# A change to a kernel

A Trainium2 kernel in raw Bass. Each change is traced through the code before it is run; then its result is given, and at the end why.

## The inputs

From the reference program:

~~~python
kernel_name = 'mk_cond_resid_d1_seqx_r2_a332c3'
_drawn_inputs = setup_inputs
def setup_inputs(seed: int=0):
    np.random.seed(seed)
    _w = jnp.asarray
    def _rec_inputs():
        import jax
        import jax.numpy as jnp
        _rk = jax.random.key(seed)
        x = -0.000125 + 0.9999 * jax.random.normal(jax.random.fold_in(_rk, 1), (32, 128, 512), jnp.float32)
        _lenS = 128 - jax.random.randint(jax.random.fold_in(_rk, 7), (32,), 0, max(1, 128 // 4) + 1, jnp.int32)
        _lenS2 = 128 - jax.random.randint(jax.random.fold_in(_rk, 8), (32,), 0, max(1, 128 // 4) + 1, jnp.int32)
        cond_1024 = -0.00493535 + 1.00056 * jax.random.normal(jax.random.fold_in(_rk, 11), (32, 512), jnp.float32)
        return (x, cond_1024)
    x, cond_1024 = _rec_inputs()
    def _L0_cond_setup():
        import jax, jax.numpy as jnp
        import numpy as np
        import math
        D = 512
        H = 512
        key = jax.random.key(seed)
        k1, k2, k3, k4 = jax.random.split(key, 4)
        x = jax.random.normal(k1, (64, 256, D), dtype=jnp.float32)
        h0 = jax.random.normal(k2, (64, H), dtype=jnp.float32)
        Wx = jax.random.normal(k3, (D, 4 * H), dtype=jnp.float32) / math.sqrt(D)
        Wh = jax.random.normal(k4, (H, 4 * H), dtype=jnp.float32) / math.sqrt(H)
        b = jnp.zeros((4 * H,), dtype=jnp.float32)
        return {'x': x, 'h0': h0, 'Wx': Wx, 'Wh': Wh, 'b': b}
    _L0_cond_all = _L0_cond_setup()
    _L0_cond_in = {k: v for k, v in _L0_cond_all.items() if k in ('Wx', 'Wh', 'b')}
    del _L0_cond_all
    return {'x': x, 'cond_1024': cond_1024, 'L0_cond_Wx': _L0_cond_in['Wx'], 'L0_cond_Wh': _L0_cond_in['Wh'], 'L0_cond_b': _L0_cond_in['b']}
def setup_inputs(seed=0):
    import zlib
    import numpy as np
    out = dict(_drawn_inputs(seed))
    spreads = {'L0_cond_b': (0.0, 0.1)}
    factors = {'cond_1024': 3.314}
    for name, (base, spread) in spreads.items():
        noise = np.random.default_rng([zlib.crc32(name.encode()), seed]).standard_normal(out[name].shape)
        drawn = base * np.exp(spread * noise) if base else spread * noise
        out[name] = jnp.asarray(drawn.astype(out[name].dtype))
    for name, factor in factors.items():
        out[name] = (out[name] * factor).astype(out[name].dtype)
    return out
~~~

## The kernel

This version passes the check below. Parts that the changes do not touch are left out, as marked.

~~~python
import concourse.bass as bass
from concourse import mybir
from contextlib import ExitStack
def lstm_residual_kernel(nc: bass.Bass, x0: bass.AP, xT: bass.AP, h0T: bass.AP, wx: bass.AP, wh: bass.AP,
                         bias: bass.AP, out: bass.AP):
    fp32 = mybir.dt.float32
    fp16 = mybir.dt.float16
    i32 = mybir.dt.int32
    ALU = mybir.AluOpType
    ACT = mybir.ActivationFunctionType
    AX = mybir.AxisListType
    RMAX = bass.bass_isa.ReduceOp.max
    P, KC, NF, B = x0.shape
    XC = KC * B
    T = NF + xT.shape[1]
    NS = P // B
    G = bias.shape[1] // NS
    HS = G // 4
    C = 2
    U = 6
    YS = 6
    H2 = G // 2
    TS = 24
    Q0 = TS // C
    LOOP0 = 5
    LOOP1 = 20
    XB = XC // 2
    SW = 4 * C * XB
    TW = KC // 2 * NS * H2
    AHEAD = 5
    N32 = 6
    NX32 = 7
    NA = 24
    W = NS * G
    XM = 8
    NX = T // XM
    NXA = NA // XM
    PIECE = 1024
    NP = KC * W // PIECE
    XU = 3 * KC
    X_DUE = [XU * (t + AHEAD + 1) for t in range(N32)]
    X_DUE += [X_DUE[-1] + 1042 * (t - N32 + 1) // 100 for t in range(N32, TS - 4)]
    X_DUE += [X_DUE[-1] + 7, XU * TS]
    OPEN = 24
    ZC = 64
    halves = [slice(0, HS // 2), slice(HS // 2, HS)]
    TINY = 2.0 ** -48
    EXPONENT = 0x7F800000
    W_ROOM = [2.0 ** -12, 2.0 ** -14 * W]
    X_ROOM = 2.0 ** -14 * XM * XC
    with ExitStack() as ctx:
        def sb(name, shape, dt=fp32):
            return ctx.enter_context(nc.sbuf_tensor(name, shape, dt))
        def sem(name):
            return ctx.enter_context(nc.semaphore(name))
        w32 = [sb(f"w{n}_32", [P, KC * W]) for n in "xh"]
        w_hi = [sb(f"w{n}_hi", [P, KC * W], fp16) for n in "xh"]
        w_lo = [sb(f"w{n}_lo", [P, KC * W], fp16) for n in "xh"]
# ... lines 59 to 62 left out
        bias_raw = sb("bias_raw", [P, G])
# ... lines 64 to 75 left out
        w_magn = [sb(f"w{n}_magn", [P, KC]) for n in "xh"]
        x_magn = sb("x_magn", [P, NX])
        most = sb("most", [P, 4])
        most_all = sb("most_all", [P, 4])
        pow2 = sb("pow2", [P, 4])
        scl = sb("scl", [P, 24])
        warm = sb("warm", [P, 1])
        z = [ctx.enter_context(nc.psum_tensor(f"z{i}", [P, G], fp32)) for i in range(U)]
        spare = ctx.enter_context(nc.psum_tensor("spare", [P, G], fp32))
        bias_row = w_lo[0][0:1, 0:2 * W].bitcast(fp32)
        ones = y[0:1, 0, 0:B]
        x_by_kc = x_all[:, 0:NF * XC].rearrange("p (k t b) -> p k t b", k=KC, t=NF)
        w_scale = [scl[:, 0:1], scl[:, 1:2]]
        inv_w = [scl[:, 2:3], scl[:, 3:4]]
        s_both, x_scale, h_scale, z_unscale, h_unscale = (
            [scl[:, 6 + 5 * r + i:7 + 5 * r + i] for r in range(2)] for i in range(5))
        x_and_h_scale = [scl[:, 7 + 5 * r:9 + 5 * r] for r in range(2)]
        x_share, h_share = scl[:, 4:5], scl[:, 5:6]
        h0_loaded = sem("h0_loaded")
        bias_loaded = sem("bias_loaded")
        w_loaded = [[sem(f"w{n}_loaded{kc}") for kc in range(KC)] for n in "xh"]
        wx_first = sem("wx_first")
        x_first = [sem(f"x_first{i}") for i in range(2)]
        ones_set = sem("ones_set")
        bias_whole = sem("bias_whole")
        bias_spread = sem("bias_spread")
        x_loaded = [sem(f"x_loaded{n}") for n in range(NX)]
        stored = [sem(f"stored{i}") for i in range(YS // C)]
        zeros_set = sem("zeros_set")
        c_zeroed = sem("c_zeroed")
        opened = sem("opened")
        o_seeded = sem("o_seeded")
# ... lines 108 to 145 left out
        wh_magn_ready = sem("wh_magn_ready")
        x_magn_ready = sem("x_magn_ready")
        most_ready = sem("most_ready")
        all_ready = sem("all_ready")
        scalar_done = sem("scalar_done")
        w_scale_ready = sem("w_scale_ready")
        scales_ready = sem("scales_ready")
        w_hi_ready = [sem("wx_hi_ready"), sem("wh_hi_ready")]
        w_lo_ready = [sem("wx_lo_ready"), sem("wh_lo_ready")]
        xa_hi = w32[0][:, 0:3 * SW // 2].bitcast(fp16)
        xa_lo = w32[0][:, 3 * SW // 2:3 * SW].bitcast(fp16)
        sums = w32[0][:, 3 * SW:3 * SW + SW // 2]
        ev = w32[0][:, 2 * W:2 * W + H2]
        e7 = w32[0][:, 2 * W + H2:2 * W + 2 * H2]
        bias_d = w32[0][:, 2 * W + 2 * H2:2 * W + 3 * H2]
        bias_o = x_abs[:, :].bitcast(fp32)
        t16 = w32[1][:, :].bitcast(fp16)
        t_hi = [t16[:, i * TW:(i + 1) * TW] for i in range(4)]
        t_lo = [t16[:, (4 + i) * TW:(5 + i) * TW] for i in range(4)]
        def wx_block(row, part, piece):
            first = (2 * row + piece) * W
            return w32[0][:, first:first + W].rearrange("p (j c) -> p j c", j=NS)[:, :, part * H2:(part + 1) * H2]
        def split_count(t):
            return 1 + (t - NX32 + 1) // C
        block = ctx.enter_context(nc.Block())
        @block.sync
        def _(sp):
            def load_x(n):
                first = max(n * XM, NF)
                sp.dma_start(x_all[:, first * XC:(n + 1) * XM * XC],
                             xT[:, first - NF:(n + 1) * XM - NF, :]).then_inc(x_loaded[n], 16)
            def store(it, u):
                sp.wait_ge(y_ready, it * U + u + C)
                sp.dma_start(out[:, bass.ds(it * U + u, C), :],
                             y[:, u:u + C, :]).then_inc(stored[u // C], 16)
            sp.dma_start(bias_row, bias).then_inc(bias_loaded, 16)
            sp.dma_start(x_by_kc[:, 0, :, :], x0[:, 0, :, :]).then_inc(x_first[0], 16)
            first_kc, loaded_kc = (v.rearrange("p (j c) -> p j c", j=NS) for v in (wx[:, 0, :], w32[0][:, 0:W]))
            sp.dma_start(loaded_kc[:, :, 0:H2], first_kc[:, :, 0:H2]).then_inc(wx_first, 16)
            sp.dma_start(loaded_kc[:, :, H2:G], first_kc[:, :, H2:G]).then_inc(w_loaded[0][0], 16)
            sp.dma_start(x_by_kc[:, 1:KC, :, :], x0[:, 1:KC, :, :]).then_inc(x_first[1], 16)
            for n in range(2):
                for kc in range(1 - n, KC):
                    sp.dma_start(w32[n][:, kc * W:(kc + 1) * W], (wx, wh)[n][:, kc, :]).then_inc(w_loaded[n][kc], 16)
                if n == 0:
                    sp.dma_start(hT[:, :], h0T).then_inc(h0_loaded, 16)
            for n in range(NX):
                load_x(n)
            with sp.Fori(1, T // U + 1) as it:
                for u in range(0, U, C):
                    store(it - 1, u)
            for u in range(0, T % U, C):
                store(T // U, u)
            for i in range(YS // C):
                sp.wait_ge(stored[i], 16 * (T // U + (1 if i * C < T % U else 0)))
        @block.tensor
        def _(pe):
            def product_kc(u, stationary, moving, cols, kc, last):
                for j in range(NS):
                    mm = pe.matmul(z[u][j * B:(j + 1) * B, :], stationary[:, cols + kc * B:cols + (kc + 1) * B],
                                   moving[:, kc * W + j * G:kc * W + (j + 1) * G], start=False,
                                   stop=last and kc == KC - 1, skip_group_check=True)
                return mm
            def product(u, stationary, moving, cols, last):
                for kc in range(KC):
                    mm = product_kc(u, stationary, moving, cols, kc, last)
                return mm
            def x32_kc(t, u, kc):
                first = (kc * NF + t) * B if t < NF else t * XC + kc * B
                for j in range(NS):
                    mm = pe.matmul(z[u][j * B:(j + 1) * B, :], x_all[:, first:first + B],
                                   w32[0][:, kc * W + j * G:kc * W + (j + 1) * G], start=False, stop=False,
                                   skip_group_check=True)
                return mm
            def x_part(t, u, first=0, count=XU):
                if first == 0:
                    pe.wait_ge(seeded, t + 1)
                    pe.wait_ge(xs_lo, split_count(t))
                for i in range(first, first + count):
                    if i < KC:
                        product_kc(u, x_hi, w_hi[0], u * XC, i, False)
                    elif i < 2 * KC:
                        product_kc(u, x_lo, w_hi[0], u * XC, i - KC, False)
                    else:
                        if t == NX32:
                            pe.wait_ge(w_lo_ready[0], NP // KC * (i - 2 * KC + 1))
                        product_kc(u, x_hi, w_lo[0], u * XC, i - 2 * KC, False)
            def h_part(t, u, k):
                for half in range(2):
                    pe.wait_ge(hi_ready, 2 * (t - N32) + half + 1)
                    if half == 0 and k is not None:
                        pe.wait_ge(c22_added, k)
                    for w in (w_hi[1], w_lo[1]):
                        for kc in (2 * half, 2 * half + 1):
                            product_kc(u, hT_hi, w, 0, kc, False)
                pe.wait_ge(lo_ready, t - N32 + 1)
                product(u, hT_lo, w_hi[1], 0, True).then_inc(z_done, 1)
            def block_product(u, part, first, b_hi, b_lo, begin=0, end=6):
                for n in range(begin, end):
                    a, b = ((xa_hi, b_hi), (xa_hi, b_lo), (xa_lo, b_hi))[n // 2]
                    i = n % 2
                    for j in range(NS):
                        mm = pe.matmul(z[u][j * B:(j + 1) * B, part * H2:(part + 1) * H2],
                                       a[:, first + i * B:first + (i + 1) * B], b(i, j), start=False, stop=True,
                                       skip_group_check=True)
                return mm
            def wx_of(tile, row, part):
                def at(i, j):
                    first = (2 * row + i) * W + j * G + part * H2
                    return tile[:, first:first + H2]
                return at
            def t_of(tile):
                return lambda i, j: tile[:, (i * NS + j) * H2:(i * NS + j + 1) * H2]
            b11, b21, b22 = ([wx_of(w[0], row, part) for w in (w_hi, w_lo)]
                             for row, part in ((0, 0), (1, 0), (1, 1)))
            t1, t2, t3, t4 = ([t_of(t_hi[i]), t_of(t_lo[i])] for i in range(4))
            def even_block(k, u, begin=True, go_on=True):
                n, o = (u // C + 2) % 3, (u // C + 1) % 3
                if begin:
# ... lines 265 to 267 left out
                if go_on:
# ... lines 269 to 271 left out
                    block_product(2 * o + 1, 1, o * SW + 4 * XB, *t1).then_inc(p5_done, 1)
            def odd_block(k, u, begin=True, go_on=True):
                n, o = (u // C + 2) % 3, (u // C + 1) % 3
                if begin:
# ... lines 276 to 281 left out
                    block_product(2 * o, 1, o * SW + 7 * XB, *b22).then_inc(p3_done, 1)
            pe.wait_ge(zeros_set, 1)
            for i in range(U):
                for j in range(NS):
                    mm = pe.matmul(z[i][j * B:(j + 1) * B, :], zeros[:, 0:B], zeros[:, 0:G], start=True, stop=True)
                mm.then_inc(opened, 1)
            pe.wait_ge(ones_set, 1)
            pe.wait_ge(bias_loaded, 16)
            for j in range(NS):
                mm = pe.matmul(z[U - 1][j * B:(j + 1) * B, :], ones, bias_row[:, j * G:(j + 1) * G], start=True,
                               stop=True)
            mm.then_inc(bias_whole, 1)
            for k in range(OPEN):
                for j in range(NS):
                    pe.matmul(spare[j * B:(j + 1) * B, 0:ZC], zeros[:, 0:B], zeros[:, 0:ZC], start=True, stop=True)
            pe.wait_ge(x_first[0], 16)
            for part in range(2):
                pe.wait_ge((wx_first, w_loaded[0][0])[part], 16)
                for t in range(AHEAD):
                    if part == 0:
# ... lines 302 to 307 left out
            for kc in range(1, KC):
                pe.wait_ge(w_loaded[0][kc], 16)
                for t in range(AHEAD):
                    x32_kc(t, t, kc)
# ... lines 312 to 315 left out
            for t in range(LOOP0 * U):
                if t == 0:
                    for kc in range(KC):
                        pe.wait_ge(w_loaded[1][kc], 16)
                        mm = product_kc(0, hT, w32[1], 0, kc, True)
                    mm.then_inc(z_done, 1)
                elif t < N32:
                    for kc in range(KC):
                        if kc % 2 == 0:
                            pe.wait_ge(hT_half if kc == 0 else hT_ready, t)
                        mm = product_kc(t % U, hT, w32[1], 0, kc, True)
                    mm.then_inc(z_done, 1)
                else:
                    if t == N32:
                        pe.wait_ge(w_hi_ready[1], NP)
                        pe.wait_ge(w_lo_ready[1], NP)
                    if t < NX32:
                        pe.wait_ge(rescaled, t - N32 + 1)
                    h_part(t, t % U, t // C - Q0 + 1 if t >= TS and t % C == 1 else None)
                if t + AHEAD < NX32:
# ... lines 336 to 338 left out
                    for kc in range(1 if t == 0 else 0, KC):
                        mm = x32_kc(t + AHEAD, (t + AHEAD) % U, kc)
                    if t + AHEAD >= N32:
                        mm.then_inc(x_whole, 1)
                else:
                    if t + AHEAD == NX32:
                        pe.wait_ge(w_hi_ready[0], NP)
                    while t < TS - 2 and done < X_DUE[t]:
                        x_part(done // XU, done // XU % U, done % XU, 1)
                        done += 1
                if t == TS - 3:
                    pe.wait_ge(t_lo_ready, 8)
                k = t // C + 2 - Q0
# ... lines 352 to 371 left out
        def _(act):
            act.wait_ge(zeros_set, 1)
            nc.scalar.activation(warm[:, :], zeros[:, 0:1], ACT.Sigmoid)
            def gates(t, u, unscale, scale):
                act.wait_ge(z_done, t + 1)
                z_if = z[u][:, 0:2 * HS].rearrange("p (a c) -> p a c", a=2)
                ifo_if = ifo[:, 0:2 * HS].rearrange("p (a c) -> p a c", a=2)
                for s in halves:
                    nc.scalar.activation(ifo_if[:, :, s], z_if[:, :, s], ACT.Sigmoid, scale=unscale).then_inc(if_ready, 1)
                    nc.scalar.activation(g[:, s], z[u][:, 3 * HS + s.start:3 * HS + s.stop], ACT.Tanh,
                                         scale=unscale).then_inc(g_ready, 1)
                nc.scalar.activation(ifo[:, 2 * HS:3 * HS], z[u][:, 2 * HS:3 * HS], ACT.Sigmoid,
                                     scale=unscale).then_inc(o_ready, 1)
                if scale is not None:
                    act.wait_ge(o_ready, t + 1)
                    nc.scalar.activation(ifo[:, 2 * HS:3 * HS], ifo[:, 2 * HS:3 * HS], ACT.Copy,
                                         scale=scale).then_inc(os_ready, 1)
                for k, s in enumerate(halves):
                    act.wait_ge(cT_ready, 2 * t + k + 1)
                    nc.scalar.activation(tanhcT[:, s], cT[:, s], ACT.Tanh).then_inc(tanhc_ready, 1)
            def seed(u, scale):
                nc.scalar.activation(z[u][:, :], bias_raw[:, :], ACT.Copy, scale=scale).then_inc(seeded, 1)
            def seed_pair(u):
                nc.scalar.activation(z[u][:, :], bias_o[:, :], ACT.Copy, scale=s_both[1]).then_inc(o_seeded, 1)
            def half_of(u, part):
                return z[u][:, part * H2:(part + 1) * H2]
            def after_even(k, u, begin=True, go_on=True):
                n, o = (u // C + 2) % 3, (u // C + 1) % 3
                if begin:
                    act.wait_ge(p1_done, k + 1)
                    nc.scalar.activation(half_of(2 * n, 0), half_of(2 * n + 1, 1), ACT.Copy).then_inc(c11_copied, 1)
                if go_on:
                    act.wait_ge(p5_done, k)
                    nc.scalar.activation(half_of(2 * o, 1), half_of(2 * o + 1, 1), ACT.Copy).then_inc(c12_copied, 1)
            def after_odd(k, u, first=False):
                n = (u // C + 2) % 3
                act.wait_ge(p7_done, k + 1)
                if not first:
                    act.wait_ge(v_added, 2 * k)
                nc.scalar.activation(ev[:, :], half_of(2 * n + 1, 1), ACT.Copy).then_inc(v_copied, 1)
                if not first:
                    act.wait_ge(c22_added, k)
                nc.scalar.activation(e7[:, :], half_of(2 * n + 1, 0), ACT.Copy).then_inc(v_copied, 1)
            def xa_hi_direct(q, k, slot, reuse=True):
                if reuse:
                    act.wait_ge(p3_done, k - 2)
                nc.scalar.activation(xa_hi[:, slot * SW:slot * SW + SW // 2], x_all[:, bass.ds(q * C * XC, C * XC)],
                                     ACT.Copy, scale=x_scale[1]).then_inc(xa_hi_ready, 1)
            def xa_hi_sums(k, slot):
                act.wait_ge(sums_ready, 4 * k + 4)
                nc.scalar.activation(xa_hi[:, slot * SW + SW // 2:(slot + 1) * SW], sums[:, :], ACT.Copy,
                                     scale=x_scale[1]).then_inc(xa_hi_ready, 1)
            def x_half(t, n, r):
                nc.scalar.activation(x_hi[:, t % U * XC:(t % U + n) * XC], x_all[:, t * XC:(t + n) * XC], ACT.Copy,
                                     scale=x_scale[r]).then_inc(xs_hi, 1)
            def wh_half(first, end):
                for p in range(first, end):
                    s = slice(p * PIECE, (p + 1) * PIECE)
                    nc.scalar.activation(w_hi[1][:, s], w32[1][:, s], ACT.Copy,
                                         scale=w_scale[1]).then_inc(w_hi_ready[1], 1)
            def rescale(i):
                act.wait_ge(x_whole, i + 1)
                u = (N32 + i) % U
                nc.scalar.activation(z[u][:, :], z[u][:, :], ACT.Copy, scale=s_both[0]).then_inc(rescaled, 1)
            def t_half(i, piece):
                s = slice(piece * TW // 2, (piece + 1) * TW // 2)
                src = wx_block(*((0, 1), (0, 0), (1, 1), (1, 0))[i], piece)
                act.wait_ge(t_summed, 4 * piece + i + 1)
                nc.scalar.activation(t_hi[i][:, s].rearrange("p (j c) -> p j c", j=NS), src, ACT.Copy,
                                     scale=w_scale[0]).then_inc(t_hi_ready, 1)
            def x_mean(n):
                if n == 0:
                    act.wait_ge(x_first[0], 16)
                    act.wait_ge(x_first[1], 16)
                else:
                    act.wait_ge(x_magn_ready, n)
                act.wait_ge(x_loaded[n], 16)
                nc.scalar.activation(x_abs[:, :], x_all[:, n * XM * XC:(n + 1) * XM * XC], ACT.Abs,
                                     scale=1.0 / (XM * XC), accum_out=x_magn[:, n:n + 1]).then_inc(x_magn_ready, 1)
            act.wait_ge(bias_whole, 1)
            nc.scalar.activation(bias_raw[:, :], z[U - 1][:, :], ACT.Copy).then_inc(bias_spread, 1)
            act.wait_ge(bias_spread, 1)
            for i in range(U):
                act.wait_ge(opened, i + 1)
                seed(i, 1.0)
            for kc in range(KC):
                act.wait_ge(w_loaded[1][kc], 16)
                nc.scalar.activation(w_hi[1][:, kc * W:(kc + 1) * W], w32[1][:, kc * W:(kc + 1) * W], ACT.Abs,
                                     scale=1.0 / W, accum_out=w_magn[1][:, kc:kc + 1]).then_inc(wh_magn_ready, 1)
            unscale_reg = act.alloc_register("unscale_reg")
            for t in range(LOOP0 * U):
                if t == N32:
                    act.reg_load(unscale_reg, z_unscale[0][0:1, :].bitcast(i32))
                if t == NA:
                    act.reg_load(unscale_reg, z_unscale[1][0:1, :].bitcast(i32))
                if t + 1 >= N32:
                    act.wait_ge(scales_ready, 1 if t + 1 < NA else 2)
                gates(t, t % U, 1.0 if t < N32 else unscale_reg,
                      None if t + 1 < N32 else h_scale[0 if t + 1 < NA else 1])
                act.wait_ge(o_ready, t + 1)
                if t == 1:
                    act.wait_ge(wh_magn_ready, KC)
                    act.wait_ge(w_scale_ready, 2)
                    wh_half(0, 2)
                    act.wait_ge(scales_ready, 1)
                    x_half(NX32, 1, 0)
                elif t >= 2 and t % C == 0 and t + U < TS:
                    r = 0 if t + U < NA else 1
                    act.wait_ge(scales_ready, r + 1)
                    x_half(t + U, C, r)
                if t + U < NX32:
                    seed(t % U, 1.0)
                elif t + U < TS:
                    r = 0 if t + U < NA else 1
                    act.wait_ge(scales_ready, r + 1)
                    seed(t % U, s_both[r])
                if t == 0:
                    for n in range(NXA):
                        x_mean(n)
                elif t == 2:
                    wh_half(2, 4)
                elif t == 3:
                    wh_half(4, 7)
                elif t == 4:
                    wh_half(7, 8)
                    for i in range(NX32 - N32):
                        rescale(i)
                if 5 <= t < 12:
                    for n in range(NXA + 2 * (t - 5), min(NXA + 2 * (t - 4), NX)):
                        x_mean(n)
                if 12 <= t < 20:
                    t_half((t - 12) % 4, (t - 12) // 4)
                k = t // C + 2 - Q0
                if t % C == 0:
                    if k >= 0:
                        after_even(k, t % U, go_on=k > 0)
                    if k + 1 >= 0:
                        xa_hi_sums(k + 1, (k + 1 + Q0) % 3)
                else:
# ... lines 511 to 516 left out
                    if k + 2 == 0:
                        act.wait_ge(scales_ready, 2)
                        act.wait_ge(t_lo_ready, 4)
                    if k + 2 >= 0:
# ... lines 521 to 545 left out
                        seed_pair(t % U)
                    if t // C + 4 < T // C:
                        xa_hi_direct(k + 2 + Q0, k + 2, (k + 2 + Q0) % 3)
        @block.vector
        def _(dve):
            nc.vector.memset(zeros[:, :], 0.0).then_inc(zeros_set, 1)
            nc.vector.memset(ones, 1.0).then_inc(ones_set, 1)
            nc.vector.memset(c[:, :], 0.0).then_inc(c_zeroed, 1)
            dve.wait_ge(c_zeroed, 1)
            count = [0]
            def link(ins):
                count[0] += 1
                ins.then_inc(scalar_done, 1)
                dve.wait_ge(scalar_done, count[0])
            def power(i):
                dve.wait_ge(all_ready, i + 1)
                link(nc.vector.tensor_scalar(pow2[:, i:i + 1], most_all[:, i:i + 1], TINY, None, ALU.max))
                link(nc.vector.tensor_scalar(pow2[:, i:i + 1].bitcast(i32), pow2[:, i:i + 1].bitcast(i32), EXPONENT,
                                             None, ALU.bitwise_and))
            def weight_scale(n):
                power(n)
                link(nc.vector.tensor_scalar(inv_w[n], pow2[:, n:n + 1], W_ROOM[n], None, ALU.mult))
                nc.vector.reciprocal(w_scale[n], inv_w[n]).then_inc(w_scale_ready, 1)
                link(nc.vector.tensor_scalar((x_share, h_share)[n], inv_w[n], (X_ROOM, 2.0 ** -15)[n], None, ALU.mult))
                dve.wait_ge(w_scale_ready, n + 1)
            def split_lo(n, p):
                s = slice(p * PIECE, (p + 1) * PIECE)
                dve.wait_ge(w_hi_ready[n], p + 1)
                nc.vector.scalar_tensor_tensor(out=w_lo[n][:, s], in0=w32[n][:, s], scalar=w_scale[n],
                                               in1=w_hi[n][:, s], op0=ALU.mult,
                                               op1=ALU.subtract).then_inc(w_lo_ready[n], 1)
            def x_most(r):
                dve.wait_ge(x_magn_ready, NXA if r == 0 else NX)
                nc.vector.tensor_reduce(most[:, 2 + r:3 + r], x_magn[:, 0:NXA] if r == 0 else x_magn[:, NXA:NX],
                                        AX.X, ALU.max).then_inc(most_ready, 1)
            def common_scales(r):
                power(2 + r)
                link(nc.vector.scalar_tensor_tensor(out=z_unscale[r], in0=pow2[:, 2 + r:3 + r], scalar=x_share,
                                                    in1=h_share, op0=ALU.mult, op1=ALU.max))
                link(nc.vector.reciprocal(s_both[r], z_unscale[r]))
                link(nc.vector.tensor_scalar(x_and_h_scale[r], scl[:, 2:4], s_both[r], None, ALU.mult))
                nc.vector.reciprocal(h_unscale[r], h_scale[r]).then_inc(scales_ready, 1)
                dve.wait_ge(scales_ready, r + 1)
            def split_x(t, n, u, r):
                src = x_all[:, bass.ds(t * XC, n * XC)]
                s = slice(u * XC, (u + n) * XC)
                dve.wait_ge(xs_hi, split_count(t))
                nc.vector.scalar_tensor_tensor(out=x_lo[:, s], in0=src, scalar=x_scale[r], in1=x_hi[:, s],
                                               op0=ALU.mult, op1=ALU.subtract).then_inc(xs_lo, 1)
            def cell(t, plain=False):
                def forget(k):
                    dve.wait_ge(if_ready, 2 * t + k + 1)
                    s = halves[k]
                    nc.vector.tensor_tensor(c[:, s], ifo[:, HS + s.start:HS + s.stop], c[:, s],
                                            ALU.mult).then_inc(fc_ready, 1)
                def let_in(k):
                    dve.wait_ge(g_ready, 2 * t + k + 1)
                    nc.vector.tensor_tensor(ig[:, halves[k]], ifo[:, halves[k]], g[:, halves[k]],
                                            ALU.mult).then_inc(ig_ready, 1)
                def add(k):
                    dve.wait_ge(fc_ready, 2 * t + k + 1)
                    dve.wait_ge(ig_ready, 2 * t + k + 1)
                    nc.vector.tensor_tensor(c[:, halves[k]], c[:, halves[k]], ig[:, halves[k]],
                                            ALU.add).then_inc(c_ready, 1)
                def turn(k):
                    dve.wait_ge(c_ready, 2 * t + k + 1)
                    nc.vector.transpose(cT[:, halves[k]], c[:, halves[k]]).then_inc(cT_ready, 1)
                forget(0)
                let_in(0)
                forget(1)
                add(0)
                let_in(1)
                turn(0)
                add(1)
                if plain:
                    dve.wait_ge(o_ready, t + 1)
                else:
                    dve.wait_ge(os_ready, t - N32 + 2)
                turn_o(0)
                turn(1)
            def turn_o(k):
                nc.vector.transpose(oT[:, halves[k]],
                                    ifo[:, 2 * HS + halves[k].start:2 * HS + halves[k].stop]).then_inc(oT_ready, 1)
# ... lines 629 to 641 left out
            def plain_h(t):
                for k, s in enumerate(halves):
                    dve.wait_ge(tanhc_ready, 2 * t + k + 1)
                    dve.wait_ge(oT_ready, 2 * t + k + 1)
                    nc.vector.tensor_tensor(hT[:, s], tanhcT[:, s], oT[:, s],
                                            ALU.mult).then_inc(hT_half if k == 0 else hT_ready, 1)
                    if k == 0:
                        turn_o(1)
# ... lines 650 to 660 left out
            def t_sum(n):
                piece, i = n // 4, n % 4
                if i == 0:
                    a, b, op = (1, 1), (0, 1), ALU.subtract
                elif i == 1:
                    a, b, op = (0, 1), (0, 0), ALU.subtract
                elif i == 2:
                    a, b, op = (0, 0), (1, 1), ALU.add
                else:
                    a, b, op = (1, 0), (0, 0), ALU.subtract
                if n > 0:
                    dve.wait_ge(t_summed, n)
                nc.vector.tensor_tensor(wx_block(*a, piece), wx_block(*a, piece), wx_block(*b, piece),
                                        op).then_inc(t_summed, 1)
            def t_rest(n):
                i, piece = n % 4, n // 4
                s = slice(piece * TW // 2, (piece + 1) * TW // 2)
                src = wx_block(*((0, 1), (0, 0), (1, 1), (1, 0))[i], piece)
                dve.wait_ge(t_hi_ready, n + 1)
                nc.vector.scalar_tensor_tensor(out=t_lo[i][:, s].rearrange("p (j c) -> p j c", j=NS), in0=src,
                                               scalar=w_scale[0],
                                               in1=t_hi[i][:, s].rearrange("p (j c) -> p j c", j=NS), op0=ALU.mult,
                                               op1=ALU.subtract).then_inc(t_lo_ready, 1)
            def x_sums(q, k, again=True):
                a11, a12, a21, a22 = (x_all[:, bass.ds(q * C * XC + i * XB, XB)] for i in range(4))
                s1, s2, s3, s4 = (sums[:, i * XB:(i + 1) * XB] for i in range(4))
                if again:
                    dve.wait_ge(xa_hi_ready, 2 * k)
                    dve.wait_ge(xa_lo_ready, 2 * k)
                nc.vector.tensor_tensor(s1, a21, a22, ALU.add).then_inc(sums_ready, 1)
                nc.vector.tensor_tensor(s3, a11, a21, ALU.subtract).then_inc(sums_ready, 1)
                dve.wait_ge(sums_ready, 4 * k + 1)
                nc.vector.tensor_tensor(s2, s1, a11, ALU.subtract).then_inc(sums_ready, 1)
                dve.wait_ge(sums_ready, 4 * k + 3)
                nc.vector.tensor_tensor(s4, a12, s2, ALU.subtract).then_inc(sums_ready, 1)
# ... lines 696 to 705 left out
            def half_of(u, part):
                return z[u][:, part * H2:(part + 1) * H2]
            def after_even(k, u):
                o = (u // C + 1) % 3
                dve.wait_ge(c12_copied, k)
                nc.vector.tensor_tensor(half_of(2 * o + 1, 1), half_of(2 * o + 1, 1), e7[:, :],
                                        ALU.add).then_inc(c22_added, 1)
            def after_odd(k, u):
                n = (u // C + 2) % 3
                dve.wait_ge(v_copied, 2 * k + 2)
                nc.vector.tensor_tensor(half_of(2 * n + 1, 1), half_of(2 * n + 1, 1), bias_d[:, :],
                                        ALU.add).then_inc(v_added, 1)
                nc.vector.tensor_tensor(half_of(2 * n + 1, 0), half_of(2 * n + 1, 0), ev[:, :],
                                        ALU.add).then_inc(v_added, 1)
            def pair_bias():
                nc.vector.memset(bias_o[:, 0:H2], 0.0).then_inc(bias_ready, 1)
                nc.vector.tensor_copy(bias_o[:, H2:G], bias_raw[:, 0:H2]).then_inc(bias_ready, 1)
            def pair_bias_change():
                dve.wait_ge(t_lo_ready, 4)
                link(nc.vector.tensor_tensor(bias_d[:, :], bias_raw[:, H2:G], bias_raw[:, 0:H2], ALU.subtract))
                link(nc.vector.tensor_scalar(bias_d[:, :], bias_d[:, :], s_both[1], None, ALU.mult))
            for kc in range(KC):
                dve.wait_ge(w_loaded[0][kc], 16)
                if kc == 0:
                    dve.wait_ge(wx_first, 16)
                nc.vector.tensor_reduce(w_magn[0][:, kc:kc + 1], w32[0][:, kc * W:(kc + 1) * W], AX.X, ALU.max,
                                        apply_absolute_value=True).then_inc(wx_magn_ready, 1)
            dve.wait_ge(wx_magn_ready, KC)
            nc.vector.tensor_reduce(most[:, 0:1], w_magn[0][:, :], AX.X, ALU.max).then_inc(most_ready, 1)
            weight_scale(0)
            for p in range(NP):
                s = slice(p * PIECE, (p + 1) * PIECE)
                nc.vector.tensor_scalar(w_hi[0][:, s], w32[0][:, s], w_scale[0], None, ALU.mult).then_inc(w_hi_ready[0], 1)
            dve.wait_ge(bias_spread, 1)
            for p in range(3):
                split_lo(0, p)
            for t in range(LOOP0 * U):
                cell(t, t + 1 < N32)
                r = 0 if t + 1 < NA else 1
                if t + 1 < N32:
                    plain_h(t)
# ... lines 747 to 749 left out
                output(t, t // U, t % U, 1.0 if t + 1 < N32 else h_unscale[r])
                if t % C == 0 and k >= 1:
                    after_even(k, t % U)
                elif t % C == 1 and k >= 0:
                    after_odd(k, t % U)
                if t == 0:
                    dve.wait_ge(wh_magn_ready, KC)
                    nc.vector.tensor_reduce(most[:, 1:2], w_magn[1][:, :], AX.X, ALU.max).then_inc(most_ready, 1)
                    split_lo(0, 3)
                    weight_scale(1)
                    split_lo(0, 4)
                    split_lo(0, 5)
                elif t == 1:
                    x_most(0)
                    split_lo(0, 6)
                    common_scales(0)
                    split_x(NX32, 1, NX32 % U, 0)
                    split_lo(0, 7)
                elif t == 2:
                    split_lo(1, 0)
                elif t == 3:
                    for p in range(2, 5):
                        split_lo(1, p)
                elif t == 4:
                    split_lo(1, 5)
                if t >= 2 and t % C == 0 and t + U < TS:
                    split_x(t + U, C, t % U, 0 if t + U < NA else 1)
                if t == 2:
                    split_lo(1, 1)
                elif t == 4:
                    split_lo(1, 6)
                    split_lo(1, 7)
                elif 5 <= t < 13:
                    t_sum(t - 5)
                elif 13 <= t < 21:
                    t_rest(t - 13)
                if t == 12:
                    pair_bias()
                    x_most(1)
                elif t == 13:
                    common_scales(1)
                elif t == 19:
                    pair_bias_change()
                if t % C == 1 and k + 2 >= 0:
                    x_sums(k + 2 + Q0, k + 2, again=k + 2 > 0)
                elif t % C == 0 and k + 1 >= 0:
                    xa_rest(k + 1 + Q0, k + 1, (k + 1 + Q0) % 3)
            with dve.Fori(LOOP0, LOOP1) as it:
# ... lines 798 to 826 left out
        def _(pool):
            for i in range(4):
                pool.wait_ge(most_ready, i + 1)
                nc.gpsimd.partition_all_reduce(most_all[:, i:i + 1], most[:, i:i + 1], P, RMAX).then_inc(all_ready, 1)
def kernel(x, cond_1024, L0_cond_Wx, L0_cond_Wh, L0_cond_b):
# ... lines 832 to 834 left out
    from concourse.bass_utils import run_bass_kernel_spmd
    x = np.asarray(x)
    B, T, D = x.shape
    NS, HS, KC, P = 4, 128, 4, 128
    wx, wh = (np.asarray(w).reshape(NS, KC, 32, 4, NS, HS).transpose(0, 2, 1, 4, 3, 5).reshape(P, KC, NS * 4 * HS)
              for w in (L0_cond_Wx, L0_cond_Wh))
    bias = np.asarray(L0_cond_b).reshape(4, NS, HS).transpose(1, 0, 2).reshape(1, NS * 4 * HS)
    xT = x.reshape(B, T, NS, KC, 32).transpose(2, 4, 1, 3, 0).reshape(P, T, KC, B)
    NF = 6
    arrays = {
        "x0": xT[:, 0:NF].transpose(0, 2, 1, 3),
        "xT": xT[:, NF:].reshape(P, T - NF, KC * B),
        "h0T": np.asarray(cond_1024).reshape(B, NS, KC, 32).transpose(1, 3, 2, 0).reshape(P, KC * B),
        "wx": wx,
        "wh": wh,
        "bias": bias,
    }
    arrays = {f"in_{k}": np.ascontiguousarray(v) for k, v in arrays.items()}
    nc = bacc.Bacc("TRN2", target_bir_lowering=False, num_devices=1)
    args = [nc.dram_tensor(k, v.shape, mb.dt.from_np(v.dtype), kind="ExternalInput").ap() for k, v in arrays.items()]
    args.append(nc.dram_tensor("out_y", (P, T, KC * B), mb.dt.float32, kind="ExternalOutput").ap())
    lstm_residual_kernel(nc, *args)
# ... lines 857 to 860 left out
~~~

## The check

Each version is built for the chip and then run in the instruction-level simulator with its race detector on. The run must end, and the outputs must be finite and agree with the reference within bounds. A version can fail by a data race, a semaphore race, a deadlock, NaN or inf, wrong values, a read of memory that it has not written, or a refusal by the build. The simulator fills memory that was never written with NaN and refuses most reads of bytes that still belong to an earlier tile. The race detector takes semaphore waits and drains, with what follows from them, as order. Queue order serves between TensorE's matmuls and transposes, except in the row-tile case below; on another engine it does not order a compute instruction's write after an earlier compute instruction's read, whatever the distance. It also counts as data races, when nothing orders them, two engines on one PSUM bank and 32-partition quadrant, reads included; two matmuls from different row tiles of one tiling mode into one bank and quadrant; and two Pool instructions in which different Q7 cores both read or both write the same 16 partitions, the cores being counted from each operand's start partition. A wait on an engine's compute instruction covers its earlier compute instructions. Most reads of SBUF or PSUM bytes last written under another tensor's name are refused, padding included.

## Change 1, to the kernel above

~~~diff
--- before.py
+++ after.py
@@ -14,13 +14,13 @@
     XC = KC * B
     T = NF + xT.shape[1]
     NS = P // B
-    G = bias.shape[1] // NS
+    G = bias.shape[1]
     HS = G // 4
     C = 2
     U = 6
     YS = 6
     H2 = G // 2
-    TS = 24
+    TS = 26
     Q0 = TS // C
     LOOP0 = 5
     LOOP1 = 20
@@ -29,7 +29,7 @@
     TW = KC // 2 * NS * H2
     AHEAD = 5
     N32 = 6
-    NX32 = 7
+    NX32 = 8
     NA = 24
     W = NS * G
     XM = 8
@@ -39,10 +39,10 @@
     NP = KC * W // PIECE
     XU = 3 * KC
     X_DUE = [XU * (t + AHEAD + 1) for t in range(N32)]
-    X_DUE += [X_DUE[-1] + 1042 * (t - N32 + 1) // 100 for t in range(N32, TS - 4)]
+    X_DUE += [X_DUE[-1] + 1058 * (t - N32 + 1) // 100 for t in range(N32, TS - 4)]
     X_DUE += [X_DUE[-1] + 7, XU * TS]
-    OPEN = 24
-    ZC = 64
+    OPEN = 16
+    ZC = 192
     halves = [slice(0, HS // 2), slice(HS // 2, HS)]
     TINY = 2.0 ** -48
     EXPONENT = 0x7F800000
@@ -82,8 +82,6 @@
         warm = sb("warm", [P, 1])
         z = [ctx.enter_context(nc.psum_tensor(f"z{i}", [P, G], fp32)) for i in range(U)]
         spare = ctx.enter_context(nc.psum_tensor("spare", [P, G], fp32))
-        bias_row = w_lo[0][0:1, 0:2 * W].bitcast(fp32)
-        ones = y[0:1, 0, 0:B]
         x_by_kc = x_all[:, 0:NF * XC].rearrange("p (k t b) -> p k t b", k=KC, t=NF)
         w_scale = [scl[:, 0:1], scl[:, 1:2]]
         inv_w = [scl[:, 2:3], scl[:, 3:4]]
@@ -96,9 +94,6 @@
         w_loaded = [[sem(f"w{n}_loaded{kc}") for kc in range(KC)] for n in "xh"]
         wx_first = sem("wx_first")
         x_first = [sem(f"x_first{i}") for i in range(2)]
-        ones_set = sem("ones_set")
-        bias_whole = sem("bias_whole")
-        bias_spread = sem("bias_spread")
         x_loaded = [sem(f"x_loaded{n}") for n in range(NX)]
         stored = [sem(f"stored{i}") for i in range(YS // C)]
         zeros_set = sem("zeros_set")
@@ -151,6 +146,7 @@
         w_scale_ready = sem("w_scale_ready")
         scales_ready = sem("scales_ready")
         w_hi_ready = [sem("wx_hi_ready"), sem("wh_hi_ready")]
+        wx_hi_rest = sem("wx_hi_rest")
         w_lo_ready = [sem("wx_lo_ready"), sem("wh_lo_ready")]
         xa_hi = w32[0][:, 0:3 * SW // 2].bitcast(fp16)
         xa_lo = w32[0][:, 3 * SW // 2:3 * SW].bitcast(fp16)
@@ -178,7 +174,7 @@
                 sp.wait_ge(y_ready, it * U + u + C)
                 sp.dma_start(out[:, bass.ds(it * U + u, C), :],
                              y[:, u:u + C, :]).then_inc(stored[u // C], 16)
-            sp.dma_start(bias_row, bias).then_inc(bias_loaded, 16)
+            sp.dma_start(bias_raw[:, :], bias).then_inc(bias_loaded, 16)
             sp.dma_start(x_by_kc[:, 0, :, :], x0[:, 0, :, :]).then_inc(x_first[0], 16)
             first_kc, loaded_kc = (v.rearrange("p (j c) -> p j c", j=NS) for v in (wx[:, 0, :], w32[0][:, 0:W]))
             sp.dma_start(loaded_kc[:, :, 0:H2], first_kc[:, :, 0:H2]).then_inc(wx_first, 16)
@@ -227,8 +223,6 @@
                     elif i < 2 * KC:
                         product_kc(u, x_lo, w_hi[0], u * XC, i - KC, False)
                     else:
-                        if t == NX32:
-                            pe.wait_ge(w_lo_ready[0], NP // KC * (i - 2 * KC + 1))
                         product_kc(u, x_hi, w_lo[0], u * XC, i - 2 * KC, False)
             def h_part(t, u, k):
                 for half in range(2):
@@ -285,12 +279,6 @@
                 for j in range(NS):
                     mm = pe.matmul(z[i][j * B:(j + 1) * B, :], zeros[:, 0:B], zeros[:, 0:G], start=True, stop=True)
                 mm.then_inc(opened, 1)
-            pe.wait_ge(ones_set, 1)
-            pe.wait_ge(bias_loaded, 16)
-            for j in range(NS):
-                mm = pe.matmul(z[U - 1][j * B:(j + 1) * B, :], ones, bias_row[:, j * G:(j + 1) * G], start=True,
-                               stop=True)
-            mm.then_inc(bias_whole, 1)
             for k in range(OPEN):
                 for j in range(NS):
                     pe.matmul(spare[j * B:(j + 1) * B, 0:ZC], zeros[:, 0:B], zeros[:, 0:ZC], start=True, stop=True)
@@ -342,7 +330,9 @@
                         mm.then_inc(x_whole, 1)
                 else:
                     if t + AHEAD == NX32:
-                        pe.wait_ge(w_hi_ready[0], NP)
+                        pe.wait_ge(w_hi_ready[0], NP - 2)
+                        pe.wait_ge(wx_hi_rest, 2)
+                        pe.wait_ge(w_lo_ready[0], NP)
                     while t < TS - 2 and done < X_DUE[t]:
                         x_part(done // XU, done // XU % U, done % XU, 1)
                         done += 1
@@ -424,6 +414,10 @@
             def x_half(t, n, r):
                 nc.scalar.activation(x_hi[:, t % U * XC:(t % U + n) * XC], x_all[:, t * XC:(t + n) * XC], ACT.Copy,
                                      scale=x_scale[r]).then_inc(xs_hi, 1)
+            def wh_mean(kc):
+                act.wait_ge(w_loaded[1][kc], 16)
+                nc.scalar.activation(w_hi[1][:, kc * W:(kc + 1) * W], w32[1][:, kc * W:(kc + 1) * W], ACT.Abs,
+                                     scale=1.0 / W, accum_out=w_magn[1][:, kc:kc + 1]).then_inc(wh_magn_ready, 1)
             def wh_half(first, end):
                 for p in range(first, end):
                     s = slice(p * PIECE, (p + 1) * PIECE)
@@ -448,16 +442,16 @@
                 act.wait_ge(x_loaded[n], 16)
                 nc.scalar.activation(x_abs[:, :], x_all[:, n * XM * XC:(n + 1) * XM * XC], ACT.Abs,
                                      scale=1.0 / (XM * XC), accum_out=x_magn[:, n:n + 1]).then_inc(x_magn_ready, 1)
-            act.wait_ge(bias_whole, 1)
-            nc.scalar.activation(bias_raw[:, :], z[U - 1][:, :], ACT.Copy).then_inc(bias_spread, 1)
-            act.wait_ge(bias_spread, 1)
+            act.wait_ge(bias_loaded, 16)
             for i in range(U):
                 act.wait_ge(opened, i + 1)
                 seed(i, 1.0)
-            for kc in range(KC):
-                act.wait_ge(w_loaded[1][kc], 16)
-                nc.scalar.activation(w_hi[1][:, kc * W:(kc + 1) * W], w32[1][:, kc * W:(kc + 1) * W], ACT.Abs,
-                                     scale=1.0 / W, accum_out=w_magn[1][:, kc:kc + 1]).then_inc(wh_magn_ready, 1)
+            for kc in range(KC - 1):
+                wh_mean(kc)
+            act.wait_ge(w_scale_ready, 1)
+            for p in range(NP - 2, NP):
+                s = slice(p * PIECE, (p + 1) * PIECE)
+                nc.scalar.activation(w_hi[0][:, s], w32[0][:, s], ACT.Copy, scale=w_scale[0]).then_inc(wx_hi_rest, 1)
             unscale_reg = act.alloc_register("unscale_reg")
             for t in range(LOOP0 * U):
                 if t == N32:
@@ -469,13 +463,11 @@
                 gates(t, t % U, 1.0 if t < N32 else unscale_reg,
                       None if t + 1 < N32 else h_scale[0 if t + 1 < NA else 1])
                 act.wait_ge(o_ready, t + 1)
-                if t == 1:
-                    act.wait_ge(wh_magn_ready, KC)
-                    act.wait_ge(w_scale_ready, 2)
-                    wh_half(0, 2)
-                    act.wait_ge(scales_ready, 1)
-                    x_half(NX32, 1, 0)
-                elif t >= 2 and t % C == 0 and t + U < TS:
+                if t == 0:
+                    wh_mean(KC - 1)
+                elif t == 4:
+                    wh_half(6, 8)
+                if t >= 2 and t % C == 0 and t + U < TS:
                     r = 0 if t + U < NA else 1
                     act.wait_ge(scales_ready, r + 1)
                     x_half(t + U, C, r)
@@ -486,21 +478,25 @@
                     act.wait_ge(scales_ready, r + 1)
                     seed(t % U, s_both[r])
                 if t == 0:
-                    for n in range(NXA):
+                    x_mean(0)
+                elif t == 1:
+                    for n in range(1, NXA):
                         x_mean(n)
+                    act.wait_ge(wh_magn_ready, KC)
+                    act.wait_ge(w_scale_ready, 2)
+                    wh_half(0, 1)
                 elif t == 2:
-                    wh_half(2, 4)
+                    wh_half(1, 4)
                 elif t == 3:
-                    wh_half(4, 7)
-                elif t == 4:
-                    wh_half(7, 8)
-                    for i in range(NX32 - N32):
-                        rescale(i)
-                if 5 <= t < 12:
-                    for n in range(NXA + 2 * (t - 5), min(NXA + 2 * (t - 4), NX)):
+                    wh_half(4, 6)
+                elif 4 <= t < 4 + NX32 - N32:
+                    rescale(t - 4)
+                if 5 <= t < 14:
+                    first = NXA + (3 * (t - 5) + 1) // 2
+                    for n in range(first, min(first + 1 + t % 2, NX)):
                         x_mean(n)
-                if 12 <= t < 20:
-                    t_half((t - 12) % 4, (t - 12) // 4)
+                elif 14 <= t < 22:
+                    t_half((t - 14) % 4, (t - 14) // 4)
                 k = t // C + 2 - Q0
                 if t % C == 0:
                     if k >= 0:
@@ -549,7 +545,6 @@
         @block.vector
         def _(dve):
             nc.vector.memset(zeros[:, :], 0.0).then_inc(zeros_set, 1)
-            nc.vector.memset(ones, 1.0).then_inc(ones_set, 1)
             nc.vector.memset(c[:, :], 0.0).then_inc(c_zeroed, 1)
             dve.wait_ge(c_zeroed, 1)
             count = [0]
@@ -570,7 +565,10 @@
                 dve.wait_ge(w_scale_ready, n + 1)
             def split_lo(n, p):
                 s = slice(p * PIECE, (p + 1) * PIECE)
-                dve.wait_ge(w_hi_ready[n], p + 1)
+                if n == 0 and p >= NP - 2:
+                    dve.wait_ge(wx_hi_rest, p - NP + 3)
+                else:
+                    dve.wait_ge(w_hi_ready[n], p + 1)
                 nc.vector.scalar_tensor_tensor(out=w_lo[n][:, s], in0=w32[n][:, s], scalar=w_scale[n],
                                                in1=w_hi[n][:, s], op0=ALU.mult,
                                                op1=ALU.subtract).then_inc(w_lo_ready[n], 1)
@@ -733,11 +731,10 @@
             dve.wait_ge(wx_magn_ready, KC)
             nc.vector.tensor_reduce(most[:, 0:1], w_magn[0][:, :], AX.X, ALU.max).then_inc(most_ready, 1)
             weight_scale(0)
-            for p in range(NP):
+            for p in range(NP - 2):
                 s = slice(p * PIECE, (p + 1) * PIECE)
                 nc.vector.tensor_scalar(w_hi[0][:, s], w32[0][:, s], w_scale[0], None, ALU.mult).then_inc(w_hi_ready[0], 1)
-            dve.wait_ge(bias_spread, 1)
-            for p in range(3):
+            for p in range(4):
                 split_lo(0, p)
             for t in range(LOOP0 * U):
                 cell(t, t + 1 < N32)
@@ -753,42 +750,37 @@
                 elif t % C == 1 and k >= 0:
                     after_odd(k, t % U)
                 if t == 0:
+                    split_lo(0, 4)
                     dve.wait_ge(wh_magn_ready, KC)
                     nc.vector.tensor_reduce(most[:, 1:2], w_magn[1][:, :], AX.X, ALU.max).then_inc(most_ready, 1)
-                    split_lo(0, 3)
-                    weight_scale(1)
-                    split_lo(0, 4)
                     split_lo(0, 5)
                 elif t == 1:
+                    weight_scale(1)
+                    split_lo(0, 6)
                     x_most(0)
-                    split_lo(0, 6)
+                    split_lo(0, 7)
                     common_scales(0)
-                    split_x(NX32, 1, NX32 % U, 0)
-                    split_lo(0, 7)
-                elif t == 2:
-                    split_lo(1, 0)
                 elif t == 3:
-                    for p in range(2, 5):
-                        split_lo(1, p)
-                elif t == 4:
-                    split_lo(1, 5)
+                    split_lo(1, 3)
+                    split_lo(1, 4)
                 if t >= 2 and t % C == 0 and t + U < TS:
                     split_x(t + U, C, t % U, 0 if t + U < NA else 1)
                 if t == 2:
-                    split_lo(1, 1)
+                    for p in range(3):
+                        split_lo(1, p)
                 elif t == 4:
-                    split_lo(1, 6)
-                    split_lo(1, 7)
+                    for p in range(5, 8):
+                        split_lo(1, p)
                 elif 5 <= t < 13:
                     t_sum(t - 5)
-                elif 13 <= t < 21:
-                    t_rest(t - 13)
-                if t == 12:
+                elif t == 14:
+                    x_most(1)
+                    common_scales(1)
+                elif 15 <= t < 23:
+                    t_rest(t - 15)
+                if t == 17:
                     pair_bias()
-                    x_most(1)
-                elif t == 13:
-                    common_scales(1)
-                elif t == 19:
+                elif t == 20:
                     pair_bias_change()
                 if t % C == 1 and k + 2 >= 0:
                     x_sums(k + 2 + Q0, k + 2, again=k + 2 > 0)
@@ -838,7 +830,7 @@
     NS, HS, KC, P = 4, 128, 4, 128
     wx, wh = (np.asarray(w).reshape(NS, KC, 32, 4, NS, HS).transpose(0, 2, 1, 4, 3, 5).reshape(P, KC, NS * 4 * HS)
               for w in (L0_cond_Wx, L0_cond_Wh))
-    bias = np.asarray(L0_cond_b).reshape(4, NS, HS).transpose(1, 0, 2).reshape(1, NS * 4 * HS)
+    bias = np.asarray(L0_cond_b).reshape(4, NS, HS).transpose(1, 0, 2).reshape(NS, 1, 4 * HS)
     xT = x.reshape(B, T, NS, KC, 32).transpose(2, 4, 1, 3, 0).reshape(P, T, KC, B)
     NF = 6
     arrays = {
@@ -847,7 +839,7 @@
         "h0T": np.asarray(cond_1024).reshape(B, NS, KC, 32).transpose(1, 3, 2, 0).reshape(P, KC * B),
         "wx": wx,
         "wh": wh,
-        "bias": bias,
+        "bias": np.broadcast_to(bias, (NS, B, 4 * HS)).reshape(P, 4 * HS),
     }
     arrays = {f"in_{k}": np.ascontiguousarray(v) for k, v in arrays.items()}
     nc = bacc.Bacc("TRN2", target_bir_lowering=False, num_devices=1)
~~~

### Trace

1. Hunks in order.
 - G becomes `bias.shape[1]`; TS 24 to 26; NX32 7 to 8; `X_DUE`, `OPEN` and `ZC` change.
 - `bias_row`, `ones` and the semaphores ones_set, bias_whole and bias_spread go; `wx_hi_rest` is added.
 - The bias DMA lands in `bias_raw`; PE loses the bias matmuls and the per-piece w_lo wait, and gains three waits at t=3.
 - ACT: `wh_mean`, two pieces of w_hi[0], and a new schedule of x_mean, wh_half, rescale and t_half.
 - DVE: six w_hi[0] pieces, new split_lo order, no `split_x(NX32, 1, ...)`, later t_rest, x_most(1), common_scales(1) and pair_bias.
 - Host: bias is broadcast to [P, 512].

2. Bias. The host array is (4,1,512) broadcast to (4,32,512), then (128,512), so partition j*32+b holds shard j, matching `z[u][j * B:(j + 1) * B, :]`. G is 512 and `spare[..., 0:192]` fits its bank. ACT waits `bias_loaded, 16` before any seed. Could DVE read bias_raw too early, its bias_spread wait being gone? Its first read is pair_bias at t=17, after `dve.wait_ge(if_ready, ...)` on ACT instructions that follow ACT's bias wait. The order carries over.

3. Split of w_hi[0]. NP = 4*2048/1024 = 8. DVE writes pieces 0..5 (w_hi_ready[0] = 6); ACT writes 6 and 7 after `act.wait_ge(w_scale_ready, 1)`. split_lo(0,6) waits wx_hi_rest 1 and split_lo(0,7) waits 2. PE at t=3 waits 6, 2 and `w_lo_ready[0], NP`; all eight split_lo pieces are issued by DVE t=1. These counts agree.

4. Could t_sum, which overwrites w32[0] at DVE t=5, overtake readers? The last x32 read is PE t=2 (step 7). DVE's cell(5) follows z_done 6, later on PE. The ACT reads of pieces 6 and 7 precede wx_hi_rest, which DVE has waited on. Ordered.

5. Wh. wh_mean(0..2) runs before the loop and wh_mean(3) at ACT t=0. DVE t=0 waits `wh_magn_ready, KC`, and ACT t=1 waits w_scale_ready 2, set at DVE t=1. x_most(0) waits x_magn_ready 3, given by x_mean 0 (t=0) and 1, 2 (t=1), ahead of ACT's wait for w_scale_ready 2, so no cycle. wh_half gives piece 0, then 1..3, 4..5, 6..7; split_lo(1) takes 0..2 at t=2, 3..4 at t=3, 5..7 at t=4. Each is available in time.

6. x_mean. t=5 gives 3 and 4; t=6 gives 5; t=7 gives 6 and 7; t=9 gives 9 and 10; t=12 gives 14; t=13 has first = 3+25//2 = 15 and gives 15 alone through the `min`. All 16 are done, so x_most(1) at t=14 passes, and pair_bias at t=17 overwrites x_abs only after it.

7. Rescale. x_whole rises at PE t=1 (step 6) and t=2 (step 7). ACT rescales z0 at t=4 and z1 at t=5; PE at t=6 and t=7 waits rescaled 1 and 2. The counts match.

8. t_half and t_rest. t_half runs at 14..21 and t_rest at 15..22. With Q0 = 13, k+2 == 0 at t=19, where ACT waits t_lo_ready 4, reached at DVE t=18. PE waits 8 at t=23. These close.

9. Split numbering. `split_count(t)` returns `1 + (t - NX32 + 1) // C`. With NX32 = 7 the first split covered step 7 alone, later ones 8-9, 10-11 and so on: count(7)=1, count(8)=count(9)=2, count(23)=1+17//2=9. The old supply was one `split_x(NX32, 1, ...)` plus even t=2..16 (t+6<24), eight more: nine.

10. With NX32 = 8 the single-step split is removed, and the first split is `split_x(8, 2, ...)` at t=2. Now count(8)=1+1//2=1, but count(9)=1+2//2=2, although step 9 belongs to split 1. Does this over-wait block at once? PE t=4 runs x_part(9) and waits xs_lo 2, from DVE t=4's split_x(10), which needs ACT t=4's x_half(10). Both depend only on z_done 5, which PE issues before the x_part loop of t=4. It is late but satisfiable.

11. Middle trips. X_DUE[6] = 132+10 = 142 starts step 11 (index 132): count(11)=3, from split_x(12) at t=6, released by z_done 7, already issued. X_DUE[12] = 132+74 = 206 starts step 17 (index 204): count(17)=6, from the split at t=12. Again the needed iteration is no later than PE's own.

12. Last trip. Do the splits run out? The condition is `t >= 2 and t % C == 0 and t + U < TS`; with TS = 26, even t from 2 to 18 pass: 2, 4, 6, 8, 10, 12, 14, 16, 18. That is nine increments of xs_hi and nine of xs_lo. The last covers steps 24 and 25. split_x(24) waits `xs_hi` at count(24) = 1+17//2 = 9, which is met.

13. X_DUE[21] = 132 + 1058*16//100 = 132+169 = 301, and 21 < TS-2 = 24. So PE at t=21 reaches index 300, which is `x_part(25, 1, 0, 1)`. first == 0, so it executes `pe.wait_ge(xs_lo, split_count(25))`: 1 + (25-8+1)//2 = 1+9 = 10. Only nine increments exist.

14. Could a left-out line supply a tenth? The initial `done` and some DVE lines are left out (scaled_h, output, xa_rest, the later Fori body). In the printed code xs_lo is incremented only in split_x, and the printed split_x calls of the passing code already gave exactly nine for the required nine. Anything in the Fori body comes after t=29. DVE cell(22) needs ACT gates(22), which waits z_done 23; PE issues that in iteration 22, behind the stuck wait. So no later instruction can release it.

15. Correction to step 10: the off-by-one there is harmless for steps 9 to 23 because another split always follows; only step 25 has no follower.

16. Weighing. The buffer and ordering checks on the bias, w_hi[0] halves, x_abs and w32 close with their waits, and no earlier race was found. The wait of xs_lo for 10 against a supply of nine is certain on every schedule: PE stops at t=21, ACT and DVE then stop for z_done 23, and SP for y_ready. The forecast is a hang.

Verdict before the run: it deadlocks (chance of passing: 3 in 100).

### Result

The version deadlocked.

~~~text
DeadlockException: Deadlock detected!
simulate(): machine quiescent with 51 timeline(s) still parked — deadlock:
  core 0 I-2163: parked on SemWait { wait: SyncWait { sync_type: semaphore, id: 172, ant_name: Some("xs_lo"), wait_mode: sem_ge_imm, wait_value: Some(10), wait_reg: None }, receive_overhead_ns: 29 }
  core 0 I-2181: parked on DeviceAcq
~~~

## Trying a fix

Step 13 has it: the parked `xs_lo` wait with value 10 is `split_count(25)`, against the nine increments of step 12. With NX32 = 8 every split covers two steps, so the `+ 1` kept for the old single-step split must leave `split_count`; an extra split would cover no step.

~~~diff
--- before.py
+++ after.py
@@ -163,5 +163,5 @@
             return w32[0][:, first:first + W].rearrange("p (j c) -> p j c", j=NS)[:, :, part * H2:(part + 1) * H2]
         def split_count(t):
-            return 1 + (t - NX32 + 1) // C
+            return 1 + (t - NX32) // C
         block = ctx.enter_context(nc.Block())
         @block.sync
~~~

Steps 8 and 9 now wait for 1, steps 24 and 25 for 9, matching nine splits; `split_x` passes only even steps, whose counts stay the same. Lowering the odd counts removes no needed order, since one split writes both steps. The seeds, `x_mean` pieces and `t_lo_ready` counts close as printed. The risk is a second fault after step 25, in the left-out block products or the Fori bodies under Q0 = 13, which the hang hid. Chance of passing: 85 in 100.

The patched version passed the check.

The run confirms the count and shows no second fault behind the hang in the simulator; the patched version was not run on a chip. The patch cures the fault: steps 9 to 25 at odd numbers stop waiting for the next pair's split, and no part of the change is given up. It rests on the first split starting at step NX32 and covering two steps, as it does with NX32 = 8; with 7 and its single-step split it would give `split_count(8)` as 1, one too few. No other printed line needs mending.

## Why change 1 failed

The rule comes from the code: a wait above the total of increments never ends. By the same arithmetic a chip would hang too (not run). Before the change NX32 was 7, and the first split served step 7 alone. The `+ 1` then rounded steps 8 and 9 up together, and that extra split, `split_x(NX32, 1, NX32 % U, 0)`, brought the supply up to what step 23 waited for.

The trace in hindsight. Step 13 decided it, with the supply from step 12. One phrase is false and one is loose. Step 10's "Both depend only on z_done 5" omits other waits: `x_half(10)` also waits for `scales_ready` 1, set at DVE t = 1, so its conclusion stands. Step 16's "ACT and DVE then stop for z_done 23" is loose for DVE, which is held only through ACT, as step 14 has it: `cell(22)` waits for `if_ready` 45, which ACT's `gates(22)` would give.

Step 14 admitted left-out DVE lines; the message settles that doubt, since no tenth increment came. The failing run does not settle the checks of the bias, w_hi[0] and w32, though the pass of the patched version supports them in the simulator.

To carry over. When a change shifts the start of a paired schedule or removes its odd first element, recompute the wait formula for both members of the first and the last pair and compare the largest wait with the total of increments.
